# A change to a kernel

A Trainium2 kernel in raw Bass. Each change is traced through the code before it is run; then its result is given, and at the end why.

## The inputs

From the reference program:

~~~python
kernel_name = 'mk_adaln_d1_jaxref_r8_c58ec4'
~~~

The reference program's inputs, by name, type and shape:

~~~text
L0_attn_x: float32 [8, 512, 128]
L0_attn_wq: float32 [1024, 128]
L0_attn_wk: float32 [1024, 128]
L0_attn_wv: float32 [1024, 128]
L0_attn_wo: float32 [128, 1024]
L0_ffn_g_shared: float32 [128]
L0_ffn_W1_s: float32 [2, 128, 512]
L0_ffn_b1_s: float32 [2, 512]
L0_ffn_W2_s: float32 [2, 512, 128]
L0_ffn_b2_s: float32 [2, 128]
L0_ffn_g_routed: float32 [128]
L0_ffn_W1_r: float32 [8, 128, 512]
L0_ffn_b1_r: float32 [8, 512]
L0_ffn_W2_r: float32 [8, 512, 128]
L0_ffn_b2_r: float32 [8, 128]
L0_ffn_centroids: float32 [128, 8]
L0_c: float32 [8, 128]
L0_wmod: float32 [128, 768]
~~~

## The kernel

This version passes the check below. Parts that the changes do not touch are left out, as marked.

~~~python
from contextlib import ExitStack
import concourse.bass as bass
from concourse import mybir
F32 = mybir.dt.float32
F32R = mybir.dt.float32r
ACT = mybir.ActivationFunctionType
ALU = mybir.AluOpType
AX = mybir.AxisListType
ds = bass.ds
P = 128
BATCH, SEQ, C = 8, 512, 128
HEADS, DH = 16, 64
CHUNKS = HEADS
GT = SEQ // HEADS
NPOS = GT * CHUNKS
QUADS = BATCH * SEQ // P
GQ = P // GT
QB = SEQ // P
IT = NPOS // P
KQ = GQ * IT
PAIR = 2
KN = PAIR * KQ
GN = PAIR * GQ
E_S, E_R, HID = 2, 8, 512
E = E_S + E_R
HT = HID // P
EPS_LN = 1e-5
EPS_RMS = float(2.0 ** -23)
NEG = -1.0
TOPK = 2
RING_S, RING_T, RING_P = 2, 2, 4
STEPS = QUADS // PAIR
T_LAG = 3
QK_AT, V_AT = (0, 4, 8, 12), (2, 5, 9, 11)
Y_AT = (13, 15)
PV_LAG = 10
FN, PN = 4 * PAIR, GN // 2
RING_G, RING_O = 4, 3
class Count:
    def __init__(self, eng, n):
        self.eng, self.n = eng, n
    def __call__(self, sem, per, count):
        if isinstance(self.n, int):
            if self.n * per + count > 0:
# ... lines 45 to 47 left out
def chain(eng, sem):
    seen = [0]
    def link(ins):
        seen[0] += 1
        ins.then_inc(sem, 1)
        eng.wait_ge(sem, seen[0])
    return link
def prepare(nc, t, dram):
    with ExitStack() as ctx:
        sem = lambda name: ctx.enter_context(nc.semaphore(name))
        sb = lambda name, shape, dt=F32: ctx.enter_context(nc.sbuf_tensor(name, shape, dt))
# ... lines 59 to 61 left out
        modB_copied, var_ready, std_ready, z_ready, zT_done, hT_ready = map(
            sem, ("modB_copied", "var_ready", "std_ready", "z_ready", "zT_done", "hT_ready"))
# ... lines 64 to 69 left out
        pmod = ctx.enter_context(nc.psum_tensor("pmod", [P, 2, 512], F32))
        pT = ctx.enter_context(nc.psum_tensor("pT", [P, 2, 512], F32))
        pm = ctx.enter_context(nc.psum_tensor("pm", [P, 2, BATCH], F32))
        block = ctx.enter_context(nc.Block())
        @block.sync
        def _(sp):
            sp.dma_start(cT[:], dram["cT"]).then_inc(loaded_c, 16)
            sp.dma_start(wmod[:], dram["wmod"]).then_inc(loaded_c, 16)
            sp.dma_start(t["x"][:], dram["x"].rearrange("(q p) c -> p q c", p=P)).then_inc(loaded_x, 16)
            for name in ("wq", "wk", "wv", "wo"):
                sp.dma_start(t[name][:], dram[name + "T"]).then_inc(loaded_w, 16)
            sp.wait_ge(loaded_w, 4 * 16)
            sp.wait_ge(loaded_x, 16)
        @block.gpsimd
        def _(pool):
            link = chain(pool, pchain)
            link(pool.memset(t["ident"][:], 0.0))
            pool.affine_select(out=t["ident"][:], in_=t["ident"][:], compare_op=ALU.not_equal, fill=1.0,
                               base=0, pattern=[[-1, P]], channel_multiplier=1).then_inc(ident_ready, 1)
            link(pool.memset(t["hT"][:, QUADS:QUADS + 2, :], 0.0))
        @block.scalar
        def _(act):
            act.wait_ge(loaded_c, 32)
            act.activation(ec[:], cT[:], ACT.Exp, scale=NEG).then_inc(exp_c, 1)
            for b in range(BATCH):
                act.wait_ge(modB_done, b + 1)
                act.activation(t["modB"][:, :, b, :], pmod[:, b % 2, :].rearrange("p (k c) -> p k c", c=C),
                               ACT.Copy).then_inc(modB_copied, 1)
            act.wait_ge(var_ready, 1)
            act.activation(t["rstd"][:], t["var"][:], ACT.Sqrt).then_inc(std_ready, 1)
        @block.tensor
        def _(pe):
            pe.wait_ge(silu_ready, 1)
            for k in range(2):
                mm = pe.matmul(pm[:, k, :], wmod[:, k * C:(k + 1) * C], sc[:], start=True, stop=True)
            mm.then_inc(modT_done, 1)
            pe.wait_ge(silu_ready, 2)
            for b in range(BATCH):
                if b >= 2:
                    pe.wait_ge(modB_copied, b - 1)
                pe.matmul(pmod[:, b % 2, :], scB[:, b, :], wmod[:, 2 * C:6 * C], start=True,
                          stop=True).then_inc(modB_done, 1)
            pe.wait_ge(ident_ready, 1)
            for b in range(BATCH):
                pe.wait_ge(z_ready, b + 1)
                if b >= 2:
                    pe.wait_ge(hT_ready, b - 1)
                for q in range(QB):
                    mm = pe.transpose(pT[:, b % 2, q * P:(q + 1) * P], z[:, b % 2, q, :], t["ident"][:])
                mm.then_inc(zT_done, 1)
        @block.vector
        def _(dve):
            link = chain(dve, dchain)
            dve.wait_ge(exp_c, 1)
            link(dve.tensor_scalar(ec[:], ec[:], 1.0, None, ALU.add))
            link(dve.reciprocal(ec[:], ec[:]))
            dve.tensor_tensor(sc[:], ec[:], cT[:], ALU.mult).then_inc(silu_ready, 1)
            dve.wait_ge(silu_ready, 1)
            dve.tensor_copy(scB[:], sc[:].unsqueeze(2).to_broadcast([P, BATCH, P])).then_inc(silu_ready, 1)
            dve.wait_ge(loaded_x, 16)
            layernorm_stats(dve, link, t)
            dve.tensor_scalar(t["var"][:], t["var"][:], EPS_LN, None, ALU.add).then_inc(var_ready, 1)
            dve.wait_ge(modT_done, 1)
            link(dve.tensor_copy(t["saT"][:], pm[:, 0, :]))
            link(dve.tensor_scalar(t["caT"][:], pm[:, 1, :], 1.0, None, ALU.add))
            dve.wait_ge(std_ready, 1)
            link(dve.reciprocal(t["rstd"][:], t["rstd"][:]))
            for b in range(BATCH + 1):
                if b < BATCH:
                    if b >= 2:
                        dve.wait_ge(zT_done, b - 1)
                    for q in range(QB):
                        k = b * QB + q
                        ins = dve.tensor_scalar(z[:, b % 2, q, :], t["x"][:, k, :], t["mean"][:, k:k + 1],
                                                t["rstd"][:, k:k + 1], ALU.subtract, ALU.mult)
                    ins.then_inc(z_ready, 1)
                if b >= 1:
                    dve.wait_ge(zT_done, b)
                    dve.tensor_scalar(t["hT"][:, (b - 1) * QB:b * QB, :].rearrange("p q c -> p (q c)"),
                                      pT[:, (b - 1) % 2, :], t["caT"][:, b - 1:b], t["saT"][:, b - 1:b],
                                      ALU.mult, ALU.add).then_inc(hT_ready, 1)
            dve.wait_ge(loaded_w, 4 * 16)
            link(dve.tensor_scalar(t["wq"][:], t["wq"][:], float(DH) ** -0.5, None, ALU.mult))
            dve.wait_ge(modB_copied, BATCH)
            for k in (0, 3):
                g = t["modB"][:, k, :, :]
                link(dve.tensor_scalar(gsign[:], g, 0.0, 2.0, ALU.is_ge, ALU.mult))
                link(dve.tensor_scalar(gsign[:], gsign[:], -1.0, None, ALU.add))
                link(dve.tensor_tensor(g, g, gsign[:], ALU.mult))
                link(dve.tensor_scalar(g, g, 0.25, None, ALU.max))
                link(dve.tensor_tensor(g, g, gsign[:], ALU.mult))
            link(dve.tensor_scalar(t["modB"][:, 2, :, :], t["modB"][:, 2, :, :], 1.0, None, ALU.add))
def layernorm_stats(dve, link, t):
    st = t["stats"]
    for q in range(QUADS):
        ins = dve.bn_stats(st[:, q, :], t["x"][:, q, :])
    link(ins)
    me, m2e, mo, m2o = (st[:, :, k] for k in (1, 2, 4, 5))
    link(dve.tensor_tensor(t["mean"][:], me, mo, ALU.add))
    link(dve.tensor_tensor(t["var"][:], me, mo, ALU.subtract))
    link(dve.tensor_scalar(t["mean"][:], t["mean"][:], 0.5, None, ALU.mult))
    link(dve.scalar_tensor_tensor(out=t["var"][:], in0=t["var"][:], scalar=C / 4.0, in1=t["var"][:],
                                  op0=ALU.mult, op1=ALU.mult))
    link(dve.tensor_tensor(t["var"][:], t["var"][:], m2e, ALU.add))
    link(dve.tensor_tensor(t["var"][:], t["var"][:], m2o, ALU.add))
    link(dve.tensor_scalar(t["var"][:], t["var"][:], 1.0 / C, None, ALU.mult))
def attend(nc, t):
    with ExitStack() as ctx:
        sem = lambda name: ctx.enter_context(nc.semaphore(name))
        sb = lambda name, shape, dt=F32: ctx.enter_context(nc.sbuf_tensor(name, shape, dt))
        psum = lambda name, n: ctx.enter_context(nc.psum_tensor(name, [P, n, 512], F32))
# ... lines 181 to 188 left out
        Q = sb("Q", [P, 2, GQ, NPOS], F32R)
        KH = sb("KH", [P, 2, GQ, NPOS], F32R)
        KL = sb("KL", [P, 2, GQ, NPOS], F32R)
        V = sb("V", [P, 2, GQ, IT, DH])
        prob = sb("prob", [P, RING_P, NPOS])
        PT = sb("PT", [P, GQ, IT, NPOS])
        O = sb("O", [P, CHUNKS // 2, P])
# ... lines 196 to 199 left out
        hT, ident = t["hT"], t["ident"]
        HALF = (slice(0, DH), slice(DH, P))
        def within(n, per, index):
            return not isinstance(n, int) or 0 <= n * per + index < STEPS * per
        def fill_of(k):
            return 4 * (k // KQ + 1) + QK_AT.index(k % KQ)
# ... lines 206 to 279 left out
        def by_group(rows):
            return ps_qk[rows, 0, :].rearrange("p (c g t) -> p c g t", c=4, g=GQ)
        def into_groups(buf, rows, par, half, odd):
            v = buf[rows, par, :, :].rearrange("p g (c o t) -> p o c g t", o=2, t=GT)
            return v[:, odd, 4 * half:4 * half + 4]
# ... lines 285 to 388 left out
        block = ctx.enter_context(nc.Block())
        @block.sync
        def _(sp):
            copy_keys(sp, -1, 1)
            with sp.Fori(0, STEPS) as n:
                for quad in range(PAIR):
                    copy_keys(sp, n, quad)
            sp.wait_ge(k_copied, 64 * (QUADS + 1))
        @block.tensor
        def _(pe):
            for k in range(KQ, KN):
                project(pe, -1, k)
            steps(pe, pe_tile)
            for k in range(KQ + 1):
                pe_tile(pe, STEPS, k)
        @block.scalar
        def _(act):
            for k in range(KQ, KN):
                act_project(act, -1, k)
            steps(act, act_tile)
            for k in range(KQ + 1):
                act_tile(act, STEPS, k)
        @block.vector
        def _(dve):
            for k in range(KQ, KN):
                dve_project(dve, -1, k)
            steps(dve, dve_tile)
            for k in range(KQ + 1):
                dve_tile(dve, STEPS, k)
        @block.gpsimd
        def _(pool):
            for quad in range(2):
                pool.tensor_copy(hq[:, quad, :], hT[:, quad, :]).then_inc(hq_ready, 1)
            steps(pool, pool_tile)
def route(nc, t, dram):
    with ExitStack() as ctx:
        sem = lambda name: ctx.enter_context(nc.semaphore(name))
        sb = lambda name, shape, dt=F32: ctx.enter_context(nc.sbuf_tensor(name, shape, dt))
        (w1_loaded, w_loaded, lower_ready, var_ready, std_ready, u_ready, ms_ready, mse_ready, rms_ready, un_ready,
         tr_done, uT_ready, unT_ready, logit_done, logit_ready, expl) = map(
            sem, ("w1_loaded", "w_loaded", "lower_ready", "var_ready2", "std_ready2", "u_ready", "ms_ready", "mse_ready",
# ... lines 430 to 433 left out
        un = sb("un", [P, 2, QB, C])
# ... lines 435 to 437 left out
        lower = sb("lower", [P, E_R, E_R])
        gt_, eq = sb("gt_", [P, QUADS, E_R, E_R]), sb("eq", [P, QUADS, E_R, E_R])
        rank, ssum = sb("rank", [P, QUADS, E_R]), sb("ssum", [P, QUADS])
        p_u = ctx.enter_context(nc.psum_tensor("p_u", [P, 2, 512], F32))
        p_n = ctx.enter_context(nc.psum_tensor("p_n", [P, 2, 512], F32))
        p_l = ctx.enter_context(nc.psum_tensor("p_l", [P, 2, 512], F32))
        block = ctx.enter_context(nc.Block())
        x, y = t["x"], t["hT"]
        @block.sync
        def _(sp):
            for name in ("cent", "g2"):
                sp.dma_start(t[name][:], dram[name]).then_inc(w_loaded, 16)
            for e in range(E_S):
                sp.dma_start(t["w1"][:, e, :], dram["w1s"][e]).then_inc(w1_loaded, 16)
                sp.dma_start(t["w2"][:, e, :, :], dram["w2s"][e].rearrange("(h p) c -> p h c", p=P)).then_inc(w_loaded, 16)
            for e in range(E_R):
                sp.dma_start(t["w1"][:, E_S + e, :], dram["w1r"][e]).then_inc(w1_loaded, 16)
                sp.dma_start(t["w2"][:, E_S + e, :, :], dram["w2r"][e].rearrange("(h p) c -> p h c", p=P)).then_inc(w_loaded, 16)
            sp.dma_start(t["b1"][:, 0:E_S * HT], dram["b1s"]).then_inc(w_loaded, 16)
            sp.dma_start(t["b1"][:, E_S * HT:], dram["b1r"]).then_inc(w_loaded, 16)
            sp.dma_start(t["b2"][0:E_S, :], dram["b2s"]).then_inc(w_loaded, 16)
            sp.dma_start(t["b2"][E_S:E, :], dram["b2r"]).then_inc(w_loaded, 16)
            sp.wait_ge(w_loaded, 16 * (6 + E))
        @block.gpsimd
        def _(pool):
            link = chain(pool, pchain)
            link(pool.memset(lower[:], 1.0))
            pool.affine_select(out=lower[:], in_=lower[:], compare_op=ALU.is_gt, fill=0.0, base=0,
                               pattern=[[1, E_R], [-1, E_R]], channel_multiplier=0).then_inc(lower_ready, 1)
        @block.scalar
        def _(act):
            act.wait_ge(var_ready, 1)
            act.activation(t["rstd"][:], t["var"][:], ACT.Sqrt).then_inc(std_ready, 1)
            for k in range(QUADS):
                if k % QB == 0:
                    act.wait_ge(u_ready, k // QB + 1)
                if k >= 2:
                    act.wait_ge(ms_ready, k - 1)
                act.activation(sq[:, k % 2, :], t["u"][:, k, :], ACT.Square, accum_out=ms[:, k:k + 1]).then_inc(ms_ready, 1)
            act.wait_ge(mse_ready, 1)
            act.activation(rr[:], rr[:], ACT.Sqrt).then_inc(rms_ready, 1)
            for b in range(BATCH + 1):
                if b < BATCH:
                    act.wait_ge(tr_done, b + 1)
                    if b >= 2:
                        act.wait_ge(logit_done, b - 1)
                    act.activation(uT[:, b % 2, :], p_u[:, b % 2, :], ACT.Copy).then_inc(uT_ready, 1)
                if b >= 1:
                    act.wait_ge(logit_done, b)
                    act.activation(logit[:, (b - 1) * QB:b * QB, :],
                                   p_l[:, (b - 1) % 2, 0:QB * E_R].rearrange("p (q e) -> p q e", e=E_R),
                                   ACT.Copy).then_inc(logit_ready, 1)
            act.wait_ge(logit_ready, BATCH)
            act.activation(logit[:], logit[:], ACT.Exp, scale=NEG).then_inc(expl, 1)
        @block.tensor
        def _(pe):
            pe.wait_ge(w_loaded, 16 * (6 + E))
            for b in range(BATCH + 1):
                if b < BATCH:
                    pe.wait_ge(un_ready, b + 1)
                    if b >= 2:
                        pe.wait_ge(uT_ready, b - 1)
                        pe.wait_ge(unT_ready, b - 1)
                    for q in range(QB):
                        pe.transpose(p_u[:, b % 2, q * P:(q + 1) * P], t["u"][:, b * QB + q, :], t["ident"][:])
                        mm = pe.transpose(p_n[:, b % 2, q * P:(q + 1) * P], un[:, b % 2, q, :], t["ident"][:])
                    mm.then_inc(tr_done, 1)
                if b >= 1:
                    pe.wait_ge(uT_ready, b)
                    if b >= 3:
                        pe.wait_ge(logit_ready, b - 2)
                    for q in range(QB):
                        mm = pe.matmul(p_l[:, (b - 1) % 2, q * E_R:(q + 1) * E_R], uT[:, (b - 1) % 2, q * P:(q + 1) * P],
                                       t["cent"][:], start=True, stop=True)
                    mm.then_inc(logit_done, 1)
        @block.vector
        def _(dve):
            link = chain(dve, dchain)
            def spread(k, b):
                return t["modB"][:, k, b, :].unsqueeze(1).to_broadcast([P, QB, C])
# ... lines 518 to 524 left out
            link(ins)
            layernorm_stats(dve, link, t)
            dve.tensor_scalar(t["var"][:], t["var"][:], EPS_LN, None, ALU.add).then_inc(var_ready, 1)
            dve.wait_ge(std_ready, 1)
            link(dve.reciprocal(t["rstd"][:], t["rstd"][:]))
            for b in range(BATCH):
# ... lines 531 to 541 left out
            for b in range(BATCH + 1):
                if b < BATCH:
                    if b >= 2:
                        dve.wait_ge(tr_done, b - 1)
                    for k in range(b * QB, (b + 1) * QB):
                        ins = dve.tensor_scalar(un[:, b % 2, k % QB, :], t["u"][:, k, :], rr[:, k:k + 1], None, ALU.mult)
                    ins.then_inc(un_ready, 1)
                if b >= 1:
                    dve.wait_ge(tr_done, b)
                    dve.tensor_copy(t["unT"][:, (b - 1) * 512:b * 512], p_n[:, (b - 1) % 2, :]).then_inc(unT_ready, 1)
            dve.wait_ge(w1_loaded, 16 * E)
            dve.wait_ge(w_loaded, 16 * (6 + E))
            link(dve.tensor_scalar(t["w1"][:, 0:E_S, :], t["w1"][:, 0:E_S, :], t["g2"][:, 0:1], None, ALU.mult))
            link(dve.tensor_scalar(t["w1"][:, E_S:E, :], t["w1"][:, E_S:E, :], t["g2"][:, 1:2], None, ALU.mult))
# ... lines 556 to 573 left out
            link(dve.memset(t["gate"][:, :, 0:E_S], 1.0))
            link(dve.tensor_tensor(t["gate"][:, :, E_S:E], rank[:], ssum[:].unsqueeze(2).to_broadcast([P, QUADS, E_R]),
                                   ALU.mult))
def mix(nc, t, dram):
    with ExitStack() as ctx:
        sem = lambda name: ctx.enter_context(nc.semaphore(name))
        sb = lambda name, shape, dt=F32: ctx.enter_context(nc.sbuf_tensor(name, shape, dt))
        h_done, g_ready, w2_done, out_taken, gq_ready, gT_done, gT_ready, acc_ready, res_ready, stored = map(
            sem, ("h_done", "g_ready", "w2_done", "out_taken", "gq_ready", "gT_done", "gT_ready", "acc_ready",
                  "res_ready", "stored"))
        G = sb("G", [P, RING_G, 512])
        acc = sb("acc", [P, QB, C])
        res = sb("res", [P, QB, C])
        gq = sb("gq", [P, QB, E])
        gT = sb("gT", [E, QB, P])
        p_h = ctx.enter_context(nc.psum_tensor("p_h", [P, RING_G, 512], F32))
        p_o = ctx.enter_context(nc.psum_tensor("p_o", [P, RING_O, 512], F32))
        p_g = ctx.enter_context(nc.psum_tensor("p_g", [P, 512], F32))
        block = ctx.enter_context(nc.Block())
        units = [(e, h) for e in range(E) for h in range(HT)]
        U = len(units)
        SUMS = 1 + E_R
        sum_of = lambda e: max(0, e - E_S + 1)
        closes = lambda u: units[u][1] == HT - 1 and units[u][0] >= E_S - 1
        @block.gpsimd
        def _(pool):
            with pool.Fori(0, BATCH) as b:
                pool.wait_ge(gT_done, b + 1)
                pool.tensor_copy(gq[:], t["gate"][:, ds(b * QB, QB), :]).then_inc(gq_ready, 1)
        @block.tensor
        def _(pe):
            pe.sem_inc(w2_done, RING_G)
            pe.sem_inc(gT_done, 1)
            with pe.Fori(0, BATCH) as b:
                pe.wait_ge(gq_ready, b + 1)
                for q in range(QB):
                    mm = pe.transpose(p_g[0:E, q * P:(q + 1) * P], gq[:, q, :], t["ident"][:])
                mm.then_inc(gT_done, 1)
                def second(u):
                    e, h = units[u]
                    s = sum_of(e)
                    first = h == 0 and e in (0, *range(E_S, E))
                    if first:
                        pe.wait_ge(out_taken, b * SUMS + s + 1)
                    if u == 0:
                        pe.wait_ge(gT_ready, b + 1)
                        for q in range(QB):
                            pe.matmul(p_o[:, s % RING_O, q * P:(q + 1) * P], gT[:, q, :], t["b2"][:], start=(q == 0),
                                      stop=False, skip_group_check=True)
                    pe.wait_ge(g_ready, b * U + u + 1)
                    for q in range(QB):
                        mm = pe.matmul(p_o[:, s % RING_O, q * P:(q + 1) * P], G[:, u % RING_G, q * P:(q + 1) * P],
                                       t["w2"][:, e, h, :], start=(first and q == 0 and u > 0), stop=closes(u),
                                       skip_group_check=True)
                    mm.then_inc(w2_done, 1)
                for u in range(U + 1):
                    if u < U:
                        e, h = units[u]
                        pe.matmul(p_h[:, u % RING_G, :], t["w1"][:, e, h * P:(h + 1) * P],
                                  t["unT"][:, ds(b * 512, 512)], start=True, stop=True).then_inc(h_done, 1)
                    if u >= 1:
                        second(u - 1)
        @block.scalar
        def _(act):
            with act.Fori(0, BATCH) as b:
                for u in range(U):
                    act.wait_ge(w2_done, b * U + u + 1)
                    act.wait_ge(h_done, b * U + u + 1)
                    act.activation(G[:, u % RING_G, :], p_h[:, u % RING_G, :], ACT.Gelu,
                                   bias=t["b1"][:, u:u + 1]).then_inc(g_ready, 1)
        @block.vector
        def _(dve):
            dve.sem_inc(out_taken, RING_O)
            with dve.Fori(0, BATCH) as b:
                dve.wait_ge(gT_done, b + 2)
                dve.tensor_copy(gT[:].rearrange("e q p -> e (q p)"), p_g[0:E, :]).then_inc(gT_ready, 1)
                for s in range(SUMS):
                    last = (E_S + s) * HT
                    if s:
                        dve.wait_ge(acc_ready, b * SUMS + s)
                    dve.wait_ge(w2_done, b * U + last + RING_G)
                    bank = p_o[:, s % RING_O, :].rearrange("p (q c) -> p q c", c=C)
                    if s == 0:
                        ins = dve.tensor_tensor(acc[:], bank, t["u"][:, ds(b * QB, QB), :], ALU.add)
                    else:
                        for q in range(QB):
                            gate = t["gate"][:].rearrange("p q e -> p (q e)")[:, ds(b * (QB * E) + q * E + E_S + s - 1, 1)]
                            ins = dve.scalar_tensor_tensor(out=acc[:, q, :], in0=bank[:, q, :], scalar=gate,
                                                           in1=acc[:, q, :], op0=ALU.mult, op1=ALU.add)
                    ins.then_inc(acc_ready, 1)
                    dve.wait_ge(acc_ready, b * SUMS + s + 1)
                    dve.sem_inc(out_taken, 1)
                dve.wait_ge(stored, b * 16 + 16)
                dve.tensor_tensor(res[:], acc[:], t["modB"][:, 3, ds(b, 1), :].to_broadcast([P, QB, C]),
                                  ALU.mult).then_inc(res_ready, 1)
                dve.wait_ge(res_ready, b * 2 + 1)
                dve.tensor_tensor(res[:], res[:], t["x"][:, ds(b * QB, QB), :], ALU.add).then_inc(res_ready, 1)
        @block.sync
        def _(sp):
            sp.sem_inc(stored, 16)
            out = dram["out"].rearrange("(b q p) c -> b p q c", q=QB, p=P)
            with sp.Fori(0, BATCH) as b:
                sp.wait_ge(res_ready, b * 2 + 2)
                sp.dma_start(out[ds(b, 1)].rearrange("b p q c -> (b p) q c"), res[:]).then_inc(stored, 16)
            sp.wait_ge(stored, 16 * (BATCH + 1))
def program(nc, dram):
    with ExitStack() as ctx:
        t = {}
        def keep(name, shape, dt=F32):
            t[name] = ctx.enter_context(nc.sbuf_tensor("t_" + name, shape, dt))
# ... lines 684 to 692 left out
        with ExitStack() as first:
            for name in ("wq", "wk", "wv", "wo"):
                t[name] = first.enter_context(nc.sbuf_tensor("t_" + name, [P, CHUNKS * DH], F32))
# ... lines 696 to 698 left out
        keep("unT", [P, QUADS * P])
        keep("w1", [P, E, HID])
        keep("w2", [P, E, HT, C])
        keep("b1", [P, E * HT])
        keep("b2", [E, C])
        keep("cent", [P, E_R])
        keep("g2", [P, 2])
        keep("gate", [P, QUADS, E])
        route(nc, t, dram)
        mix(nc, t, dram)
def kernel(L0_attn_x, L0_attn_wq, L0_attn_wk, L0_attn_wv, L0_attn_wo, L0_ffn_g_shared, L0_ffn_W1_s, L0_ffn_b1_s,
           L0_ffn_W2_s, L0_ffn_b2_s, L0_ffn_g_routed, L0_ffn_W1_r, L0_ffn_b1_r, L0_ffn_W2_r, L0_ffn_b2_r,
           L0_ffn_centroids, L0_c, L0_wmod):
    import numpy as np
    import concourse.bacc as bacc
    from concourse.bass_utils import run_bass_kernel_spmd
    a = lambda v: np.asarray(v)
    arrays = {
        "x": a(L0_attn_x).reshape(BATCH * SEQ, C),
        "wqT": a(L0_attn_wq).T, "wkT": a(L0_attn_wk).T, "wvT": a(L0_attn_wv).T,
        "woT": a(L0_attn_wo).T.reshape(CHUNKS // 2, P, C).transpose(1, 0, 2).reshape(P, CHUNKS // 2 * C),
        "cT": a(L0_c).T, "wmod": a(L0_wmod),
        "g2": np.stack([a(L0_ffn_g_shared), a(L0_ffn_g_routed)], axis=1),
        "w1s": a(L0_ffn_W1_s), "w2s": a(L0_ffn_W2_s), "w1r": a(L0_ffn_W1_r), "w2r": a(L0_ffn_W2_r),
        "b1s": a(L0_ffn_b1_s).reshape(E_S * HT, P).T, "b1r": a(L0_ffn_b1_r).reshape(E_R * HT, P).T,
        "b2s": a(L0_ffn_b2_s), "b2r": a(L0_ffn_b2_r), "cent": a(L0_ffn_centroids),
    }
    arrays = {k + "_dram": np.ascontiguousarray(v) for k, v in arrays.items()}
    nc = bacc.Bacc("TRN2", target_bir_lowering=False, num_devices=1)
    dram = {k[:-5]: nc.dram_tensor(k, v.shape, F32, kind="ExternalInput").ap() for k, v in arrays.items()}
    dram["out"] = nc.dram_tensor("out_dram", (BATCH * SEQ, C), F32, kind="ExternalOutput").ap()
    program(nc, dram)
    r = run_bass_kernel_spmd(nc, [arrays], core_ids=[0])
    return r.results[0]["out_dram"].reshape(BATCH, SEQ, C)
~~~

## The check

Each version is built for the chip and then run in the instruction-level simulator with its race detector on. The run must end, and the outputs must be finite and agree with the reference within bounds. A version can fail by a data race, a semaphore race, a deadlock, NaN or inf, wrong values, a read of memory that it has not written, or a refusal by the build. The simulator fills memory that was never written with NaN and refuses most reads of bytes that still belong to an earlier tile. The race detector takes semaphore waits and drains, with what follows from them, as order. Queue order serves between TensorE's matmuls and transposes, except in the row-tile case below; on another engine it does not order a compute instruction's write after an earlier compute instruction's read, whatever the distance. It also counts as data races, when nothing orders them, two engines on one PSUM bank and 32-partition quadrant, reads included; two matmuls from different row tiles of one tiling mode into one bank and quadrant; and two Pool instructions in which different Q7 cores both read or both write the same 16 partitions, the cores being counted from each operand's start partition. A wait on an engine's compute instruction covers its earlier compute instructions. Most reads of SBUF or PSUM bytes last written under another tensor's name are refused, padding included.

## Change 1, to the kernel above

~~~diff
--- before.py
+++ after.py
@@ -3,6 +3,7 @@
 from concourse import mybir
 F32 = mybir.dt.float32
 F32R = mybir.dt.float32r
+BF16 = mybir.dt.bfloat16
 ACT = mybir.ActivationFunctionType
 ALU = mybir.AluOpType
 AX = mybir.AxisListType
@@ -35,7 +36,8 @@
 Y_AT = (13, 15)
 PV_LAG = 10
 FN, PN = 4 * PAIR, GN // 2
-RING_G, RING_O = 4, 3
+RING_H, RING_G, RING_Y, RING_W = 2, 4, 3, 4
+W2_LAG, Y_LAG, SEL, BACK = 2, 3, 2, 8
 class Count:
     def __init__(self, eng, n):
         self.eng, self.n = eng, n
@@ -424,9 +426,9 @@
     with ExitStack() as ctx:
         sem = lambda name: ctx.enter_context(nc.semaphore(name))
         sb = lambda name, shape, dt=F32: ctx.enter_context(nc.sbuf_tensor(name, shape, dt))
-        (w1_loaded, w_loaded, lower_ready, var_ready, std_ready, u_ready, ms_ready, mse_ready, rms_ready, un_ready,
+        (small_loaded, y_used, x_ready, unT_hi, lower_ready, var_ready, std_ready, u_ready, ms_ready, mse_ready, rms_ready, un_ready,
          tr_done, uT_ready, unT_ready, logit_done, logit_ready, expl) = map(
-            sem, ("w1_loaded", "w_loaded", "lower_ready", "var_ready2", "std_ready2", "u_ready", "ms_ready", "mse_ready",
+            sem, ("small_loaded", "y_used", "x_ready", "unT_hi", "lower_ready", "var_ready2", "std_ready2", "u_ready", "ms_ready", "mse_ready",
                   "rms_ready", "un_ready", "tr_done", "uT_ready", "unT_ready", "logit_done", "logit_ready", "expl"))
         dchain, pchain = sem("dve_chain_c"), sem("pool_chain_c")
         z = sb("z2", [P, 2, QB, C])
@@ -435,8 +437,9 @@
         ms, rr = sb("ms", [P, QUADS]), sb("rr", [P, QUADS])
         uT = sb("uT", [P, 2, 512])
         logit = sb("logit", [P, QUADS, E_R])
-        lower = sb("lower", [P, E_R, E_R])
-        gt_, eq = sb("gt_", [P, QUADS, E_R, E_R]), sb("eq", [P, QUADS, E_R, E_R])
+        lower = sb("lower", [P, E_R, E_R], BF16)
+        gt_, eq = sb("gt_", [P, QUADS, E_R, E_R], BF16), sb("eq", [P, QUADS, E_R, E_R], BF16)
+        gu = sb("gu", [P, QB, C])
         rank, ssum = sb("rank", [P, QUADS, E_R]), sb("ssum", [P, QUADS])
         p_u = ctx.enter_context(nc.psum_tensor("p_u", [P, 2, 512], F32))
         p_n = ctx.enter_context(nc.psum_tensor("p_n", [P, 2, 512], F32))
@@ -445,25 +448,27 @@
         x, y = t["x"], t["hT"]
         @block.sync
         def _(sp):
-            for name in ("cent", "g2"):
-                sp.dma_start(t[name][:], dram[name]).then_inc(w_loaded, 16)
-            for e in range(E_S):
-                sp.dma_start(t["w1"][:, e, :], dram["w1s"][e]).then_inc(w1_loaded, 16)
-                sp.dma_start(t["w2"][:, e, :, :], dram["w2s"][e].rearrange("(h p) c -> p h c", p=P)).then_inc(w_loaded, 16)
-            for e in range(E_R):
-                sp.dma_start(t["w1"][:, E_S + e, :], dram["w1r"][e]).then_inc(w1_loaded, 16)
-                sp.dma_start(t["w2"][:, E_S + e, :, :], dram["w2r"][e].rearrange("(h p) c -> p h c", p=P)).then_inc(w_loaded, 16)
-            sp.dma_start(t["b1"][:, 0:E_S * HT], dram["b1s"]).then_inc(w_loaded, 16)
-            sp.dma_start(t["b1"][:, E_S * HT:], dram["b1r"]).then_inc(w_loaded, 16)
-            sp.dma_start(t["b2"][0:E_S, :], dram["b2s"]).then_inc(w_loaded, 16)
-            sp.dma_start(t["b2"][E_S:E, :], dram["b2r"]).then_inc(w_loaded, 16)
-            sp.wait_ge(w_loaded, 16 * (6 + E))
+            for name in ("cent", "g2", "b1", "b2T"):
+                sp.dma_start(t[name][:], dram[name]).then_inc(small_loaded, 16)
+            sp.wait_ge(y_used, 1)
+            for e in range(RING_W):
+                load_expert(sp, t, dram, e)
+            sp.wait_ge(small_loaded, 4 * 16)
         @block.gpsimd
         def _(pool):
             link = chain(pool, pchain)
             link(pool.memset(lower[:], 1.0))
             pool.affine_select(out=lower[:], in_=lower[:], compare_op=ALU.is_gt, fill=0.0, base=0,
                                pattern=[[1, E_R], [-1, E_R]], channel_multiplier=0).then_inc(lower_ready, 1)
+            for b in range(BATCH):
+                sl = slice(b * QB, (b + 1) * QB)
+                pool.wait_ge(u_ready, b + 1)
+                if b:
+                    pool.wait_ge(x_ready, 2 * b)
+                gb = t["modB"][:, 3, b, :].unsqueeze(1).to_broadcast([P, QB, C])
+                pool.tensor_tensor(gu[:], t["u"][:, sl, :], gb, ALU.mult).then_inc(x_ready, 1)
+                pool.wait_ge(x_ready, 2 * b + 1)
+                pool.tensor_tensor(x[:, sl, :], x[:, sl, :], gu[:], ALU.add).then_inc(x_ready, 1)
         @block.scalar
         def _(act):
             act.wait_ge(var_ready, 1)
@@ -481,6 +486,7 @@
                     act.wait_ge(tr_done, b + 1)
                     if b >= 2:
                         act.wait_ge(logit_done, b - 1)
+                    act.activation(t["unH"][:, b * 512:(b + 1) * 512], p_n[:, b % 2, :], ACT.Copy).then_inc(unT_hi, 1)
                     act.activation(uT[:, b % 2, :], p_u[:, b % 2, :], ACT.Copy).then_inc(uT_ready, 1)
                 if b >= 1:
                     act.wait_ge(logit_done, b)
@@ -491,7 +497,7 @@
             act.activation(logit[:], logit[:], ACT.Exp, scale=NEG).then_inc(expl, 1)
         @block.tensor
         def _(pe):
-            pe.wait_ge(w_loaded, 16 * (6 + E))
+            pe.wait_ge(small_loaded, 4 * 16)
             for b in range(BATCH + 1):
                 if b < BATCH:
                     pe.wait_ge(un_ready, b + 1)
@@ -522,7 +528,8 @@
             for b in range(BATCH):
                 sl = slice(b * QB, (b + 1) * QB)
                 ins = dve.tensor_tensor(x[:, sl, :], x[:, sl, :], y[:, sl, :], ALU.add)
-            link(ins)
+            ins.then_inc(y_used, 1)
+            dve.wait_ge(y_used, 1)
             layernorm_stats(dve, link, t)
             dve.tensor_scalar(t["var"][:], t["var"][:], EPS_LN, None, ALU.add).then_inc(var_ready, 1)
             dve.wait_ge(std_ready, 1)
@@ -547,12 +554,10 @@
                         ins = dve.tensor_scalar(un[:, b % 2, k % QB, :], t["u"][:, k, :], rr[:, k:k + 1], None, ALU.mult)
                     ins.then_inc(un_ready, 1)
                 if b >= 1:
-                    dve.wait_ge(tr_done, b)
-                    dve.tensor_copy(t["unT"][:, (b - 1) * 512:b * 512], p_n[:, (b - 1) % 2, :]).then_inc(unT_ready, 1)
-            dve.wait_ge(w1_loaded, 16 * E)
-            dve.wait_ge(w_loaded, 16 * (6 + E))
-            link(dve.tensor_scalar(t["w1"][:, 0:E_S, :], t["w1"][:, 0:E_S, :], t["g2"][:, 0:1], None, ALU.mult))
-            link(dve.tensor_scalar(t["w1"][:, E_S:E, :], t["w1"][:, E_S:E, :], t["g2"][:, 1:2], None, ALU.mult))
+                    dve.wait_ge(unT_hi, b)
+                    cols = slice((b - 1) * 512, b * 512)
+                    dve.tensor_tensor(t["unL"][:, cols], p_n[:, (b - 1) % 2, :], t["unH"][:, cols],
+                                      ALU.subtract).then_inc(unT_ready, 1)
             dve.wait_ge(expl, 1)
             score = logit
             link(dve.tensor_scalar(score[:], score[:], 1.0, None, ALU.add))
@@ -571,111 +576,238 @@
             link(dve.tensor_reduce(rank[:], gt_[:], AX.X, ALU.add))
             link(dve.scalar_tensor_tensor(out=rank[:], in0=rank[:], scalar=TOPK - 0.5, in1=score[:], op0=ALU.is_lt,
                                           op1=ALU.mult))
-            link(dve.memset(t["gate"][:, :, 0:E_S], 1.0))
-            link(dve.tensor_tensor(t["gate"][:, :, E_S:E], rank[:], ssum[:].unsqueeze(2).to_broadcast([P, QUADS, E_R]),
+            link(dve.tensor_tensor(t["gate"][:], rank[:], ssum[:].unsqueeze(2).to_broadcast([P, QUADS, E_R]),
                                    ALU.mult))
+def load_expert(sp, t, dram, e):
+    w1, w2, i = (dram["w1s"], dram["w2s"], e) if e < E_S else (dram["w1r"], dram["w2r"], e - E_S)
+    raw = t["hT"][:].rearrange("p q c -> p (q c)")[:, 2 * (e % RING_W) * HID:2 * (e % RING_W + 1) * HID]
+    sp.dma_start(raw[:, 0:HID], w1[i]).then_inc(t["w_loaded"][e % RING_W], 16)
+    sp.dma_start(raw[:, HID:].rearrange("p (h c) -> p h c", h=HT), w2[i].rearrange("(h p) c -> p h c", p=P)
+                 ).then_inc(t["w_loaded"][e % RING_W], 16)
 def mix(nc, t, dram):
     with ExitStack() as ctx:
         sem = lambda name: ctx.enter_context(nc.semaphore(name))
         sb = lambda name, shape, dt=F32: ctx.enter_context(nc.sbuf_tensor(name, shape, dt))
-        h_done, g_ready, w2_done, out_taken, gq_ready, gT_done, gT_ready, acc_ready, res_ready, stored = map(
-            sem, ("h_done", "g_ready", "w2_done", "out_taken", "gq_ready", "gT_done", "gT_ready", "acc_ready",
-                  "res_ready", "stored"))
-        G = sb("G", [P, RING_G, 512])
-        acc = sb("acc", [P, QB, C])
+        h_done, g_ready, g_hi, g_lo, w2_done = map(sem, ("h_done", "g_ready", "g_hi", "g_lo", "w2_done"))
+        y_gated, acc_done, gate_done, gate_out = sem("y_gated"), sem("acc_done"), sem("gate_done"), sem("gate_out")
+        gq_ready, gT_done, gT_hi, gT_lo, back_done, res_ready, stored = map(
+            sem, ("gq_ready", "gT_done", "gT_hi", "gT_lo", "back_done", "res_ready", "stored"))
+        w_scaled, w_hi, w_lo, sel_ready = sem("w_scaled"), sem("w_hi"), sem("w_lo"), sem("sel_ready")
+        GH, GL = sb("GH", [P, RING_G, 512], F32R), sb("GL", [P, RING_G, 512], F32R)
         res = sb("res", [P, QB, C])
-        gq = sb("gq", [P, QB, E])
-        gT = sb("gT", [E, QB, P])
-        p_h = ctx.enter_context(nc.psum_tensor("p_h", [P, RING_G, 512], F32))
-        p_o = ctx.enter_context(nc.psum_tensor("p_o", [P, RING_O, 512], F32))
-        p_g = ctx.enter_context(nc.psum_tensor("p_g", [P, 512], F32))
-        block = ctx.enter_context(nc.Block())
+        gq = sb("gq", [P, QB, E_R])
+        gT = sb("gT", [P, 512], F32R)
+        sel = sb("sel", [P, E_R, P], F32R)
+        LOW = 32
+        room = t["u"][:].rearrange("p q c -> p (q c)").rearrange("p (k n) -> p k n", n=512)
+        G, acc, part = room[:, 0:RING_G, :], room[:, RING_G, :], room[:, RING_G + 1:RING_G + 4, :]
+        psum = lambda name, n: ctx.enter_context(nc.psum_tensor(name, [P, n, 512], F32))
+        p_h, p_y, p_g, p_t = psum("p_h", RING_H), psum("p_y", RING_Y), psum("p_g", 2), psum("p_t", 1)
+        raw = t["hT"][:].rearrange("p q c -> p (q c)")
         units = [(e, h) for e in range(E) for h in range(HT)]
         U = len(units)
         SUMS = 1 + E_R
         sum_of = lambda e: max(0, e - E_S + 1)
-        closes = lambda u: units[u][1] == HT - 1 and units[u][0] >= E_S - 1
+        end_of = lambda s: (E_S + s) * HT - 1
+        def within(n, per, index):
+            return not isinstance(n, int) or 0 <= n * per + index < BATCH * per
+        def raw_of(e):
+            w = raw[:, 2 * (e % RING_W) * HID:2 * (e % RING_W + 1) * HID]
+            return w[:, 0:HID], w[:, HID:]
+        def sum_at(u, lag):
+            v = u - lag
+            for s in range(SUMS):
+                for back in (0, 1):
+                    if end_of(s) - back * U == v:
+                        return s - back * SUMS
+            return None
+        def pe_unit(pe, n, u):
+            cnt = Count(pe, n)
+            if within(n, U, u):
+                e, h = units[u]
+                if isinstance(n, int) and n == 0 and h == 0:
+                    pe.wait_ge(w_lo, 2 * (e + 1))
+                cnt(g_ready, U, u - RING_H + 1)
+                w = slice(h * P, (h + 1) * P)
+                for w1, un in (("w1H", "unH"), ("w1H", "unL"), ("w1L", "unH")):
+                    mm = pe.matmul(p_h[:, u % RING_H, :], t[w1][:, e, w], t[un][:, ds(n * 512, 512)],
+                                   start=(w1 == "w1H" and un == "unH"), stop=(w1 == "w1L"))
+                mm.then_inc(h_done, 1)
+                if u == 1:
+                    cnt(gq_ready, 1, 1)
+                    cnt(res_ready, 2, -2)
+                    for q in range(QB):
+                        mm = pe.transpose(p_t[0:E_R, 0, q * P:(q + 1) * P], gq[:, q, :], t["ident"][:])
+                    mm.then_inc(gT_done, 1)
+                s = sum_of(e)
+                if s and u == end_of(s) - SEL:
+                    if s == 1:
+                        cnt(gT_lo, 1, 1)
+                        if isinstance(n, int) and n == 0:
+                            pe.wait_ge(sel_ready, 2)
+                    cnt(gate_out, E_R, s - 2)
+                    pe.matmul(p_g[:, s % 2, :], sel[:, s - 1, :], gT[:], start=True, stop=True).then_inc(gate_done, 1)
+            v = u - W2_LAG
+            if within(n, U, v):
+                e, h = units[v % U]
+                s = sum_of(e)
+                first = (e, h) == (0, 0) or (s and h == 0)
+                closes = v % U == end_of(s)
+                if first:
+                    cnt(y_gated, SUMS, s - RING_Y + 1 if v >= 0 else s - SUMS - RING_Y + 1)
+                cnt(g_lo, U, v + 1)
+                for i, (w2, g) in enumerate((("w2H", GH), ("w2H", GL), ("w2L", GH))):
+                    mm = pe.matmul(p_y[:, s % RING_Y, :], t[w2][:, e, h * P:(h + 1) * P], g[:, v % RING_G, :],
+                                   start=bool(first and i == 0), stop=bool(closes and i == 2))
+                mm.then_inc(w2_done, 1)
+            if u == BACK and within(n, 1, -1):
+                cnt(acc_done, E_R, 0)
+                cnt(gT_lo, 1, 1 if within(n, U, u) else 0)
+                for q in range(QB):
+                    mm = pe.transpose(p_t[:, 0, q * P:(q + 1) * P], acc[:, q * P:(q + 1) * P], t["ident"][:])
+                mm.then_inc(back_done, 1)
+        def act_weights(act, e):
+            act.wait_ge(w_scaled, e + 1)
+            act.activation(t["w1H"][:, e, :], raw_of(e)[0], ACT.Copy).then_inc(w_hi, 1)
+            act.wait_ge(t["w_loaded"][e % RING_W], 32 * (e // RING_W + 1))
+            act.activation(t["w2H"][:, e, :], raw_of(e)[1], ACT.Copy).then_inc(w_hi, 1)
+        def act_unit(act, n, u):
+            cnt = Count(act, n)
+            if within(n, U, u):
+                cnt(h_done, U, u + 1)
+                cnt(g_lo, U, u - RING_G + 1)
+                act.activation(G[:, u % RING_G, :], p_h[:, u % RING_H, :], ACT.Gelu,
+                               bias=t["b1"][:, u:u + 1]).then_inc(g_ready, 1)
+                cnt(w2_done, U, u - RING_G + 1)
+                cnt(g_ready, U, u + 1)
+                act.activation(GH[:, u % RING_G, :], G[:, u % RING_G, :], ACT.Copy).then_inc(g_hi, 1)
+                if u == 2:
+                    cnt(gT_done, 1, 1)
+                    cnt(gate_done, E_R, 0)
+                    act.activation(gT[0:E_R, :], p_t[0:E_R, 0, :], ACT.Copy).then_inc(gT_hi, 1)
+        def dve_weights(dve, e):
+            for k, (hi, lo) in enumerate((("w1H", "w1L"), ("w2H", "w2L"))):
+                dve.wait_ge(w_hi, 2 * e + k + 1)
+                dve.tensor_tensor(t[lo][:, e, :], raw_of(e)[k], t[hi][:, e, :], ALU.subtract).then_inc(w_lo, 1)
+        def part_free(cnt, si):
+            before = si - 3
+            block, s = before // SUMS, before % SUMS
+            cnt(acc_done, E_R, block * E_R + max(s, 1))
+        def dve_unit(dve, n, u):
+            cnt = Count(dve, n)
+            if within(n, U, u):
+                cnt(g_hi, U, u + 1)
+                dve.tensor_tensor(GL[:, u % RING_G, :], G[:, u % RING_G, :], GH[:, u % RING_G, :],
+                                  ALU.subtract).then_inc(g_lo, 1)
+                if u == 3:
+                    cnt(gT_hi, 1, 1)
+                    dve.tensor_tensor(gT[LOW:LOW + E_R, :], p_t[0:E_R, 0, :], gT[0:E_R, :],
+                                      ALU.subtract).then_inc(gT_lo, 1)
+            si = sum_at(u, Y_LAG - 1)
+            if si is not None and si % SUMS and within(n, SUMS, si):
+                s = si % SUMS
+                i = s - (0 if si > 0 else E_R)
+                cnt(gate_done, E_R, i)
+                part_free(cnt, si)
+                dve.tensor_copy(part[:, s % 3, :], p_g[:, s % 2, :]).then_inc(gate_out, 1)
+            si = sum_at(u, Y_LAG)
+            if si is not None and within(n, SUMS, si):
+                s = si % SUMS
+                cnt(w2_done, U, end_of(s) + 1 - (U if si < 0 else 0))
+                out, y = part[:, s % 3, :], p_y[:, s % RING_Y, :]
+                if s == 0:
+                    part_free(cnt, si)
+                    ins = dve.tensor_scalar(out, y, t["b2T"][:, 0:1], t["b2T"][:, 1:2], ALU.add, ALU.add)
+                else:
+                    cnt(gate_out, E_R, s - (0 if si > 0 else E_R))
+                    ins = dve.scalar_tensor_tensor(out=out, in0=y, scalar=t["b2T"][:, E_S + s - 1:E_S + s],
+                                                   in1=out, op0=ALU.add, op1=ALU.mult)
+                ins.then_inc(y_gated, 1)
+            if u == BACK + 1 and within(n, 1, -1):
+                cnt(back_done, 1, 0)
+                cnt(stored, 16, -16)
+                dve.tensor_tensor(res[:], p_t[:, 0, :].rearrange("p (q c) -> p q c", c=C),
+                                  t["modB"][:, 3, ds(n - 1, 1), :].to_broadcast([P, QB, C]), ALU.mult
+                                  ).then_inc(res_ready, 1)
+                cnt(res_ready, 2, -1)
+                dve.tensor_tensor(res[:], res[:], t["x"][:, ds((n - 1) * QB, QB), :], ALU.add).then_inc(res_ready, 1)
+        def pool_step(pool, n):
+            cnt = Count(pool, n)
+            if within(n, 1, 0):
+                cnt(gT_done, 1, 0)
+                pool.tensor_copy(gq[:], t["gate"][:, ds(n * QB, QB), :]).then_inc(gq_ready, 1)
+                for s in range(1, SUMS):
+                    cnt(y_gated, SUMS, s + 1)
+                    if s == 1:
+                        cnt(back_done, 1, 0)
+                        pool.tensor_tensor(acc, part[:, 0, :], part[:, 1, :], ALU.add).then_inc(acc_done, 1)
+                    else:
+                        cnt(acc_done, E_R, s - 1)
+                        pool.tensor_tensor(acc, acc, part[:, s % 3, :], ALU.add).then_inc(acc_done, 1)
+        block = ctx.enter_context(nc.Block())
         @block.gpsimd
         def _(pool):
-            with pool.Fori(0, BATCH) as b:
-                pool.wait_ge(gT_done, b + 1)
-                pool.tensor_copy(gq[:], t["gate"][:, ds(b * QB, QB), :]).then_inc(gq_ready, 1)
+            for e in range(E):
+                pool.wait_ge(t["w_loaded"][e % RING_W], 32 * (e // RING_W + 1))
+                k = 0 if e < E_S else 1
+                pool.tensor_scalar(raw_of(e)[0], raw_of(e)[0], t["g2"][:, k:k + 1], 1.0, ALU.mult,
+                                   ALU.mult).then_inc(w_scaled, 1)
+                if e == 0:
+                    pool.tensor_copy(gq[:], t["gate"][:, 0:QB, :]).then_inc(gq_ready, 1)
+            for s in range(1, SUMS):
+                pool.wait_ge(y_gated, s + 1)
+                if s > 1:
+                    pool.wait_ge(acc_done, s - 1)
+                first = part[:, 0, :] if s == 1 else acc
+                pool.tensor_tensor(acc, first, part[:, s % 3, :], ALU.add).then_inc(acc_done, 1)
+            with pool.Fori(1, BATCH) as n:
+                pool_step(pool, n)
         @block.tensor
         def _(pe):
-            pe.sem_inc(w2_done, RING_G)
-            pe.sem_inc(gT_done, 1)
-            with pe.Fori(0, BATCH) as b:
-                pe.wait_ge(gq_ready, b + 1)
-                for q in range(QB):
-                    mm = pe.transpose(p_g[0:E, q * P:(q + 1) * P], gq[:, q, :], t["ident"][:])
-                mm.then_inc(gT_done, 1)
-                def second(u):
-                    e, h = units[u]
-                    s = sum_of(e)
-                    first = h == 0 and e in (0, *range(E_S, E))
-                    if first:
-                        pe.wait_ge(out_taken, b * SUMS + s + 1)
-                    if u == 0:
-                        pe.wait_ge(gT_ready, b + 1)
-                        for q in range(QB):
-                            pe.matmul(p_o[:, s % RING_O, q * P:(q + 1) * P], gT[:, q, :], t["b2"][:], start=(q == 0),
-                                      stop=False, skip_group_check=True)
-                    pe.wait_ge(g_ready, b * U + u + 1)
-                    for q in range(QB):
-                        mm = pe.matmul(p_o[:, s % RING_O, q * P:(q + 1) * P], G[:, u % RING_G, q * P:(q + 1) * P],
-                                       t["w2"][:, e, h, :], start=(first and q == 0 and u > 0), stop=closes(u),
-                                       skip_group_check=True)
-                    mm.then_inc(w2_done, 1)
-                for u in range(U + 1):
-                    if u < U:
-                        e, h = units[u]
-                        pe.matmul(p_h[:, u % RING_G, :], t["w1"][:, e, h * P:(h + 1) * P],
-                                  t["unT"][:, ds(b * 512, 512)], start=True, stop=True).then_inc(h_done, 1)
-                    if u >= 1:
-                        second(u - 1)
+            for u in range(U):
+                pe_unit(pe, 0, u)
+            with pe.Fori(1, BATCH) as n:
+                for u in range(U):
+                    pe_unit(pe, n, u)
+            for u in range(BACK + 1):
+                pe_unit(pe, BATCH, u)
         @block.scalar
         def _(act):
-            with act.Fori(0, BATCH) as b:
+            act_weights(act, 0)
+            for u in range(U):
+                if u % HT == 1 and u // HT + 1 < E:
+                    act_weights(act, u // HT + 1)
+                act_unit(act, 0, u)
+            with act.Fori(1, BATCH) as n:
                 for u in range(U):
-                    act.wait_ge(w2_done, b * U + u + 1)
-                    act.wait_ge(h_done, b * U + u + 1)
-                    act.activation(G[:, u % RING_G, :], p_h[:, u % RING_G, :], ACT.Gelu,
-                                   bias=t["b1"][:, u:u + 1]).then_inc(g_ready, 1)
+                    act_unit(act, n, u)
         @block.vector
         def _(dve):
-            dve.sem_inc(out_taken, RING_O)
-            with dve.Fori(0, BATCH) as b:
-                dve.wait_ge(gT_done, b + 2)
-                dve.tensor_copy(gT[:].rearrange("e q p -> e (q p)"), p_g[0:E, :]).then_inc(gT_ready, 1)
-                for s in range(SUMS):
-                    last = (E_S + s) * HT
-                    if s:
-                        dve.wait_ge(acc_ready, b * SUMS + s)
-                    dve.wait_ge(w2_done, b * U + last + RING_G)
-                    bank = p_o[:, s % RING_O, :].rearrange("p (q c) -> p q c", c=C)
-                    if s == 0:
-                        ins = dve.tensor_tensor(acc[:], bank, t["u"][:, ds(b * QB, QB), :], ALU.add)
-                    else:
-                        for q in range(QB):
-                            gate = t["gate"][:].rearrange("p q e -> p (q e)")[:, ds(b * (QB * E) + q * E + E_S + s - 1, 1)]
-                            ins = dve.scalar_tensor_tensor(out=acc[:, q, :], in0=bank[:, q, :], scalar=gate,
-                                                           in1=acc[:, q, :], op0=ALU.mult, op1=ALU.add)
-                    ins.then_inc(acc_ready, 1)
-                    dve.wait_ge(acc_ready, b * SUMS + s + 1)
-                    dve.sem_inc(out_taken, 1)
-                dve.wait_ge(stored, b * 16 + 16)
-                dve.tensor_tensor(res[:], acc[:], t["modB"][:, 3, ds(b, 1), :].to_broadcast([P, QB, C]),
-                                  ALU.mult).then_inc(res_ready, 1)
-                dve.wait_ge(res_ready, b * 2 + 1)
-                dve.tensor_tensor(res[:], res[:], t["x"][:, ds(b * QB, QB), :], ALU.add).then_inc(res_ready, 1)
+            zero = t["x"][:, 0:QB, :]
+            dve_weights(dve, 0)
+            dve.tensor_scalar(gT[:], raw[:, 0:512], 0.0, None, ALU.mult).then_inc(sel_ready, 1)
+            dve.tensor_tensor(sel[:], t["ident"][:, 0:E_R].unsqueeze(2).to_broadcast([P, E_R, P]),
+                              t["ident"][:, LOW:LOW + E_R].unsqueeze(2).to_broadcast([P, E_R, P]),
+                              ALU.add).then_inc(sel_ready, 1)
+            for u in range(U):
+                if u % HT == 1 and u // HT + 1 < E:
+                    dve_weights(dve, u // HT + 1)
+                dve_unit(dve, 0, u)
+            with dve.Fori(1, BATCH) as n:
+                for u in range(U):
+                    dve_unit(dve, n, u)
+            for u in range(BACK + 2):
+                dve_unit(dve, BATCH, u)
         @block.sync
         def _(sp):
-            sp.sem_inc(stored, 16)
+            for e in range(RING_W, E):
+                sp.wait_ge(w_lo, 2 * (e - RING_W + 1))
+                load_expert(sp, t, dram, e)
             out = dram["out"].rearrange("(b q p) c -> b p q c", q=QB, p=P)
             with sp.Fori(0, BATCH) as b:
                 sp.wait_ge(res_ready, b * 2 + 2)
                 sp.dma_start(out[ds(b, 1)].rearrange("b p q c -> (b p) q c"), res[:]).then_inc(stored, 16)
-            sp.wait_ge(stored, 16 * (BATCH + 1))
+            sp.wait_ge(stored, 16 * BATCH)
 def program(nc, dram):
     with ExitStack() as ctx:
         t = {}
@@ -696,14 +828,16 @@
             prepare(nc, t, dram)
             attend(nc, t)
         keep("u", [P, QUADS, C])
-        keep("unT", [P, QUADS * P])
-        keep("w1", [P, E, HID])
-        keep("w2", [P, E, HT, C])
+        for name in ("unH", "unL"):
+            keep(name, [P, QUADS * P], F32R)
+        for name in ("w1H", "w1L", "w2H", "w2L"):
+            keep(name, [P, E, HID], F32R)
         keep("b1", [P, E * HT])
-        keep("b2", [E, C])
+        keep("b2T", [P, E])
         keep("cent", [P, E_R])
         keep("g2", [P, 2])
-        keep("gate", [P, QUADS, E])
+        keep("gate", [P, QUADS, E_R])
+        t["w_loaded"] = [ctx.enter_context(nc.semaphore("w_loaded%d" % i)) for i in range(RING_W)]
         route(nc, t, dram)
         mix(nc, t, dram)
 def kernel(L0_attn_x, L0_attn_wq, L0_attn_wk, L0_attn_wv, L0_attn_wo, L0_ffn_g_shared, L0_ffn_W1_s, L0_ffn_b1_s,
@@ -720,8 +854,8 @@
         "cT": a(L0_c).T, "wmod": a(L0_wmod),
         "g2": np.stack([a(L0_ffn_g_shared), a(L0_ffn_g_routed)], axis=1),
         "w1s": a(L0_ffn_W1_s), "w2s": a(L0_ffn_W2_s), "w1r": a(L0_ffn_W1_r), "w2r": a(L0_ffn_W2_r),
-        "b1s": a(L0_ffn_b1_s).reshape(E_S * HT, P).T, "b1r": a(L0_ffn_b1_r).reshape(E_R * HT, P).T,
-        "b2s": a(L0_ffn_b2_s), "b2r": a(L0_ffn_b2_r), "cent": a(L0_ffn_centroids),
+        "b1": np.concatenate([a(L0_ffn_b1_s), a(L0_ffn_b1_r)]).reshape(E * HT, P).T,
+        "b2T": np.concatenate([a(L0_ffn_b2_s), a(L0_ffn_b2_r)]).T, "cent": a(L0_ffn_centroids),
     }
     arrays = {k + "_dram": np.ascontiguousarray(v) for k, v in arrays.items()}
     nc = bacc.Bacc("TRN2", target_bir_lowering=False, num_devices=1)
~~~

### Trace

**Step 1. The hunks, in order.**
- Constants: BF16; RING_H 2, RING_G 4, RING_Y 3, RING_W 4; the lags W2_LAG 2, Y_LAG 3, SEL 2, BACK 8.
- `route` names: semaphores `small_loaded`, `y_used`, `x_ready`, `unT_hi`; `lower`, `gt_`, `eq` in BF16; new `gu`.
- `route` sync: four small loads, then experts 0 to 3 into `t["hT"]` after `y_used`.
- `route` gpsimd: `x += u * modB[3]` through `gu`.
- `route` scalar and vector: `unH` from `p_n`, then `unL = p_n - unH`; the g2 scaling leaves; `gate` shrinks to E_R columns.
- `load_expert`: slot `e % 4` of `hT`, 1024 columns, two DMAs on `w_loaded[slot]`.
- `mix`: rewritten with F32R high and low parts, `G`/`acc`/`part` inside `t["u"]`, `gT` and `sel` for the gate, a peeled block 0, then `Fori(1, BATCH)`, then a tail.
- `program`, `kernel`: F32R keeps, `b2T`, four `w_loaded` semaphores, host arrays `b1` and `b2T`.

**Step 2. Space.** PSUM in `mix`: 2 + 3 + 2 + 1 = 8 banks, exactly full. SBUF per partition, in bytes: x 16384, hT 34·512 = 17408, modB 16384 if it holds four rows, u 16384, unH and unL 32768, four weight arrays 4·20480 = 81920, gate 1024. That is 182272. Ident, stats, mean, var, rstd, saT, caT, b1, b2T, cent and g2 add about 1970, giving about 184240. `route` adds z2 4096, un 4096, sq about 1024, ms and rr 256, uT 4096, logit 1024, lower 128, gt_ and eq 8192, gu 2048, rank 1024, ssum 128: 26112. Total about 210350 against about 208 KiB. `mix` adds 24704, which is less. The keeps are partly left out, so this is close but appears to fit.

**Step 3. hT as the staging room.** Does the first load land before y has been read? `sp.wait_ge(y_used, 1)` waits on the last x + y addition, and a wait on an engine's compute instruction covers its earlier compute instructions. The load is ordered.

**Step 4. p_n in `route`.** ACT copies bank b % 2 after `tr_done` b + 1; DVE subtracts after `unT_hi` b; PE reuses the bank at b >= 2 after `unT_ready` b - 1. For b = 2 that is DVE's subtraction of block 0, itself after ACT's copy. The bank is never shared in time.

**Step 5. x in `route`.** Pool writes x[b] after `u_ready` b + 1. Whether DVE's reads of x[b] precede that increment lies in lines 531 to 541, partly left out. `gu` is guarded by `x_ready` 2b and 2b + 1.

**Step 6. Expert ring in `mix`.** Who touches slot 0? Pool scales w1 of expert 0 after `w_loaded[0]` reaches 32. ACT makes w1H after `w_scaled` 1 and w2H, raising `w_hi` to 2. DVE raises `w_lo` to 1 (w1L) and 2 (w2L). The refill is:
`sp.wait_ge(w_lo, 2 * (e - RING_W + 1))`, and for e = 4 the value is 2. `load_expert` then writes `raw[:, 0:512]` with w1 of expert 4.

**Step 7. Does every reader of slot 0 finish before that value?** The vector block runs:
`dve_weights(dve, 0)`
`dve.tensor_scalar(gT[:], raw[:, 0:512], 0.0, None, ALU.mult).then_inc(sel_ready, 1)`.
The second line reads exactly the 512 columns of slot 0. It is issued after the instruction that raises `w_lo` to 2, and its own increment goes to `sel_ready`. A wait on a compute instruction covers it and the earlier compute ones of its engine, not later ones. The sync queue waits for `w_lo` 2 and nothing else before the DMA of expert 4; `sel_ready` is waited on only by PE, at `pe.wait_ge(sel_ready, 2)`. Nothing orders the DMA write against the DVE read. The DMA's roughly two microseconds of latency may hide it in time, but that is no order. This is a data race for e = 4. `zero = t["x"][:, 0:QB, :]` just above is defined and not used, so it supplies no other source.

**Step 8. gT itself.** The same instruction writes all of gT. ACT at u == 2 writes `gT[0:E_R, :]` after `cnt(gT_done, 1, 1)` = 1 and `gate_done` 0. Does `gT_done` 1 imply that the zeroing is over? PE raises it in unit 1, after `w_lo` 2 (unit 0), `g_ready` 0 (no wait) and `gq_ready` 1. ACT's `h_done` 3 needs PE unit 2, which waits `g_ready` 1; its h matmuls precede the `g_lo` wait. ACT's `g_lo` count at u = 2 is -1. `act_weights(1)` waits on Pool and DMA only. No item follows the DVE zeroing, so ACT's write and DVE's write of gT are unordered as well. A second race, again in block 0.

**Step 9. sel.** Selector rows k and 32 + k hold ones for column k, so the gate matmul sums the high part in rows 0 to 7 and the low part in 32 to 39. PE's first use waits `sel_ready` 2. Other rows of gT are zeros when raw is finite, which it is. Writing `gT[LOW:LOW + E_R]` from `p_t[0:E_R]` and `gT[0:E_R]` has only one SBUF input, so no two-quadrant pair arises.

**Step 10. Rings, first, middle and last trips.** p_h: unit 2 waits `g_ready` 1, freeing bank 0. G slot 0 at u = 4 waits `g_lo` 1; GH slot 0 waits `w2_done` 1; GL's write follows `g_hi`, hence the same wait. p_y: sum 3 waits `y_gated` 1. In middle block n = 4, u = 0, `g_ready` is 4·40 - 1 = 159, the previous block's last-but-one unit, so bank 0 is free. Tail n = 8: units 0 to 8 finish v = 318 and 319, then the transposes of acc after `acc_done` 64; DVE unit 9 reaches `res_ready` 16, which sync's last trip needs. Pool's block 7 step gives `acc_done` 64 after `y_gated` 72. No cycle appears.

**Step 11. p_t.** Block n's gate transposes at u = 1 wait `res_ready` 2n - 2, so earlier result reads are done. The back transposes at u = 8 wait `gT_lo` n + 1 in blocks 1 to 7, and `gT_lo` 8 in the tail. Ordered.

**Step 12. Legality.** Pool touches only SBUF; matmul pairs are F32R on both sides; the outputs are 512 fp32, one bank each. Nothing printed gives a build refusal, with the SBUF total the one tight point.

**Step 13. Weighing.** The races in steps 7 and 8 do not depend on data or on timing, since no path of waits joins the accesses. They sit early in `mix`. Wrong values are unlikely to come first, and the build would have to refuse for space to pre-empt them. The forecast is a data race on slot 0 of hT or on gT.

Verdict before the run: it fails with a data race (chance of passing: 4 in 100).

### Result

The version failed with a data race.

~~~text
RaceCondition: Single-core race (core 0)
WRITE(t_hT) without proper synchronization with prior op READ(t_hT) which is DVE instruction #1808, but this WRITE is only synchronized with DVE instructions through #1807. The current op is SDMA packets on HWDGE queue of SP (qSPDynamicHW) engines 0,1,2,3,4,5,6,7,8,9,10,11,12,13,14,15 (#151 on engine 0).
Prior Instruction I-5096 : DVE TensorScalarPtr out=[dt.float32r@gT_set:[[512, 128], [1, 512]]] in=[dt.float32@t_hT_set:[[4352, 128], [1, 512]], 0] op0=AluOpType.mult reverse0=False op1=AluOpType.bypass reverse1=False apply_transpose=False is_tensor_scalar_addr=False is_scalar_tensor_tensor=False is_tensor_tensor_scan=False negate_second_output=False  update:S[sel_ready]++1
Current Instruction I-5549 :  SP DMACopy wait:S[w_lo]>=2 out=[dt.float32@t_hT_set:[[4352, 128], [1, 512]]] in=[dt.float32@w1r_dram_set+131072:[[512, 128], [1, 512]]] queue=qSPDynamicHW mode=Copy oob_is_err=True cce_op=AluOpType.bypass single_packet=False ant_dge_precooked=True  update:S[w_loaded0]+=16
~~~

## Trying a fix

Step 7 found this: DVE #1808 is the `gT` zeroing, ordered after the `w_lo` 2 (#1807) that the DMA awaits. Placing the zeroing before that count closes step 8's `gT` race too. Step 10 overlooked a cycle: PE unit 1 awaits `gq_ready` n + 1, Pool `y_gated` 9n, DVE PE's later `w2_done` 40n.

~~~diff
--- before.py
+++ after.py
@@ -634,5 +634,5 @@
                                    start=(w1 == "w1H" and un == "unH"), stop=(w1 == "w1L"))
                 mm.then_inc(h_done, 1)
-                if u == 1:
+                if u == 5:
                     cnt(gq_ready, 1, 1)
                     cnt(res_ready, 2, -2)
@@ -682,5 +682,5 @@
                 cnt(g_ready, U, u + 1)
                 act.activation(GH[:, u % RING_G, :], G[:, u % RING_G, :], ACT.Copy).then_inc(g_hi, 1)
-                if u == 2:
+                if u == 6:
                     cnt(gT_done, 1, 1)
                     cnt(gate_done, E_R, 0)
@@ -700,5 +700,5 @@
                 dve.tensor_tensor(GL[:, u % RING_G, :], G[:, u % RING_G, :], GH[:, u % RING_G, :],
                                   ALU.subtract).then_inc(g_lo, 1)
-                if u == 3:
+                if u == 7:
                     cnt(gT_hi, 1, 1)
                     dve.tensor_tensor(gT[LOW:LOW + E_R, :], p_t[0:E_R, 0, :], gT[0:E_R, :],
@@ -784,10 +784,10 @@
         @block.vector
         def _(dve):
-            zero = t["x"][:, 0:QB, :]
-            dve_weights(dve, 0)
-            dve.tensor_scalar(gT[:], raw[:, 0:512], 0.0, None, ALU.mult).then_inc(sel_ready, 1)
+            zero = t["x"][:, 0:QB, :].rearrange("p q c -> p (q c)")
+            dve.tensor_scalar(gT[:], zero, 0.0, None, ALU.mult).then_inc(sel_ready, 1)
             dve.tensor_tensor(sel[:], t["ident"][:, 0:E_R].unsqueeze(2).to_broadcast([P, E_R, P]),
                               t["ident"][:, LOW:LOW + E_R].unsqueeze(2).to_broadcast([P, E_R, P]),
                               ALU.add).then_inc(sel_ready, 1)
+            dve_weights(dve, 0)
             for u in range(U):
                 if u % HT == 1 and u // HT + 1 < E:
~~~

The zeroing reads `x`, which nothing in `mix` overwrites, and precedes both `w_lo` increments, so PE's first wait carries it to ACT's `gT` write. Gate transposes at unit 5 let PE finish `w2_done` 40n and DVE unit 2 supply `y_gated` 9n first. ACT follows at 6, DVE at 7, before the transposes back at 8 and the first gate matmul at 9. No space or count changes. Left-out lines and later unseen faults remain the risk. Chance of passing: 85 in 100.

The patched version passed the check.

The pass confirms that the four hunks together leave no race or deadlock the check can see; the patched version was not run on a chip. No run showed the deadlock, so moving the gate transposes from unit 1 to 5 is not proven alone. The patch cures the fault. Expert 0's low parts, and so the first matmul, now follow the zeroing and `sel`. `pe.wait_ge(sel_ready, 2)` becomes redundant.

## Why change 1 failed

The deciding rule is the check's: a wait on an engine's compute instruction covers that instruction and the earlier compute instructions on that engine. A reader that stands after the counted increment stays unordered with whoever waits for it, unless another wait joins the two. Before the change every weight had its own room, loaded once and never refilled, and one instruction wrote all of `gT`.

The deadlock has the rule that an engine issues its waits in program order, so a wait is satisfiable only if no link of its chain needs work that stands behind it. Before the change each trip's `gq` copy waited only for `gT_done`, and never for the block's sums.

On a chip the order is missing too, but the operand is multiplied by 0.0, so old or new finite weights both give zeros. The reported pair therefore harms no value; only the checker objects. Not run.

ACT's unordered write of `gT[0:E_R, :]` is different: a late zeroing could erase gate values.

The trace in hindsight. The forecast was right, by the real cause: step 7 decided it. Step 8's second race is borne out by the code; no message named it, and the patched version closes it by placing the zeroing ahead of expert 0's `w_lo` increments.

Step 10 is false where it says "No cycle appears." At block n = 1 the code closes one, through the Pool copy of `gq` that stands behind block 0's last sum. The first run stopped at the race, so the deadlock was never seen in a run. The patched version moves the gate transposes behind the second matmuls that end the previous block.

The build went through, settling step 2's space doubt. Step 5 rested on left-out lines.

To carry over. When a buffer slot is refilled after a counted semaphore value, list every reader of the slot, and check that each stands at or before the instruction that raises that value, or is ordered before that instruction or the refill by other waits. When a loop is skewed across blocks, follow one handoff around all engines at the block boundary.
